# A change to a kernel

A Trainium2 kernel in raw Bass. Each change is traced through the code before it is run; then its result is given, and at the end why.

## The inputs

From the reference program:

~~~python
kernel_name = 'mk_conv_preact_d4_conv_nchw512_r2_907f02'
~~~

The reference program's inputs, by name, type and shape:

~~~text
x: float32 [16, 256, 32, 32]
L0_conv_w: float32 [256, 256]
L0_conv_bias: float32 [256]
L1_conv_w_v: float32 [32, 32, 8]
L1_conv_w1: float32 [16, 32, 8]
L1_conv_gn_gamma: float32 [128]
L1_conv_gn_beta: float32 [128]
L1_conv_w2: float32 [18, 16]
L1_conv_b2: float32 [18]
L2_conv_dw_w: float32 [256, 1, 3, 3]
L2_conv_dw_b: float32 [256]
L2_conv_bn1_g: float32 [256]
L2_conv_bn1_b: float32 [256]
L2_conv_bn1_m: float32 [256]
L2_conv_bn1_v: float32 [256]
L2_conv_pw_w: float32 [256, 256, 1, 1]
L2_conv_pw_b: float32 [256]
L2_conv_bn2_g: float32 [256]
L2_conv_bn2_b: float32 [256]
L2_conv_bn2_m: float32 [256]
L2_conv_bn2_v: float32 [256]
L3_conv_dw_w: float32 [256, 1, 3, 3]
L3_conv_dw_b: float32 [256]
L3_conv_ln_g: float32 [256]
L3_conv_ln_b: float32 [256]
L3_conv_off_w: float32 [256, 288]
L3_conv_off_b: float32 [288]
L3_conv_mask_w: float32 [256, 144]
L3_conv_mask_b: float32 [144]
L3_conv_in_w: float32 [256, 256]
L3_conv_in_b: float32 [256]
L3_conv_out_w: float32 [256, 256]
L3_conv_out_b: float32 [256]
~~~

## The kernel

This version passes the check below. Parts that the changes do not touch are left out, as marked.

~~~python
from contextlib import ExitStack
from itertools import accumulate, count
import concourse.bass as bass
import numpy as np
from concourse import mybir
F32 = mybir.dt.float32
I32 = mybir.dt.int32
ALU = mybir.AluOpType
ACT = mybir.ActivationFunctionType
AX = mybir.AxisListType
P = 128
B, C, H, W = 16, 256, 32, 32
K = C // P
N = H * W
HALF = N // 2
HR = H // 2
TILES = N // P
# ... lines 18 to 20 left out
TAPS = 9
G = 16
CG = C // G
OM = G * 3 * TAPS
TG = TILES * G
REACH = 3
E = 2 * REACH + 1
R = REACH + 1
D = 2 * R + 1
# ... lines 30 to 35 left out
HG = JB * G
QROWS = H // 4
Q = QROWS * W
XB, XP = 2, 16
YI, YB = 4, 8
QB = QROWS // YI
REACHED = YI + 2 * R
RUN = G * YI
RUNS = REACHED * RUN
SPAN = REACHED * BW
# ... lines 46 to 51 stand in the diff
SAVED = 3
POINTS = TAPS * TG
TOP = 16
UNSET = 1000
FAR = 4096
LEAD = 3
END = 1 << 30
STEP = {"gn0": -LEAD, "L0": 3}
for _name, _after, _steps in (("L1", "L0", 16), ("dyn", "L1", 9), ("L2", "dyn", 11), ("pw", "L2", 9), ("L3", "pw", 4),
                              ("ln", "L3", 11), ("om", "ln", 5), ("sparse", "om", 8), ("end", "sparse", 4)):
# ... lines 62 to 70 stand in the diff
FIRST_BAND_AT = STEP["om"] + 6
SAMPLE_AT = [STEP["L1"] + 1.1, STEP["L2"] + 2, STEP["L3"] + 2, STEP["om"] + 5]
SECOND_AT = [STEP["L1"] + 6.5, STEP["L2"] + 3, STEP["L3"] + 3, STEP["om"] + 6]
EVICT_AT = [(STEP["L1"] + 3.5, STEP["L1"] + 8.3), (STEP["L2"] + 3.1, STEP["L2"] + 4.5), (STEP["L3"] + 3.1, STEP["L3"] + 5.2),
            (STEP["om"] + 5.6, STEP["om"] + 8)]
PROJECT_AT = [STEP["dyn"] + 1.5, STEP["L2"] + 5.5, STEP["L3"] + 5.6, STEP["om"] + 8.5]
RESULT_AT = [STEP["dyn"] + 3.1, STEP["pw"], STEP["ln"] - 1, STEP["end"]]
POINTERS_AT, PLACES_AT, VALUES_AT, TURNED_AT, MIXED_AT = (STEP["L0"] + i for i in (1.5, 4.5, 8.5, 9.5, 11.5))
def merged(*streams):
    at = [next(stream, END) for stream in streams]
# ... lines 81 to 83 left out
        at[i] = next(streams[i], END)
def weave(*streams):
    at = [next(stream, END) for stream in streams]
    while min(at) < END:
        i = at.index(min(at))
        at[i] = next(streams[i], END)
COLS = {}
_at = 0
# ... lines 92 to 98 stand in the diff
WTS = {}
_at = 0
for _name, _n in (("w0", C), ("wv", C), ("w1", P), ("pw", C), ("in_w", C), ("om_w", OM), ("out_w", C)):
    WTS[_name] = (_at, _n)
# ... lines 103 to 105 left out
_at = 0
for _name, _n in (("ident", P), ("group8", P), ("mean256", P), ("code", TG), ("tap_code", TAPS), ("earlier", P), ("pixel_code", Q), ("place", TOP), ("ones", TOP), ("group_code", G), ("floor_scale", 5), ("table_at", 3),
                  ("row_at", 2), ("step_scale", 2), ("step_shift", 2), ("partition", TOP), ("minus_e", E),
                  ("half", 2), ("eps", 1)):
# ... lines 110 to 116 stand in the diff
            return ctx.enter_context(nc.sbuf_tensor(name, shape, dt))
        def sem(name):
            return ctx.enter_context(nc.semaphore(name))
        def dram(name, shape):
            return nc.dram_tensor(name, shape, F32, kind="Internal").ap()
        img_dram = dram("img_dram", [B, PADH, PADW, C])
        taps_dram = dram("taps_dram", [2, YB, REACHED, ROW])
        om_dram = dram("om_dram", [B, 3, P, POINTS])
        om_now = [dram(f"om_now_{i}", [3, P, POINTS]) for i in range(2)]
        keys_dram = dram("keys_dram", [B, P, POINTS])
# ... lines 127 to 140 stand in the diff
        om = sb("om", [P, 3, TAPS, TG])
        hatx = sb("hatx", [P, E, TAPS, HG])
        haty = sb("haty", [P, E, TAPS, HG])
        spread = sb("spread", [P, 2, 3, E, HG])
        partial = sb("partial", [P, 3 * E * HG + RING * RUNS])
        band = sb("band", [P, QB, JB, SLOTS, G, YI])
        near = sb("near", [P, JB, C])
# ... lines 148 to 154 left out
        small = sb("small", [P, 64])
# ... lines 156 to 160 left out
        zeros = sb("zeros", [P, P])
# ... lines 162 to 169 left out
        acc = work[:, 0:K * N].rearrange("p (k n) -> p k n", k=K)
# ... lines 171 to 188 left out
        def col(name, i=0, n=1):
            return cols[:, COLS[name][0] + i:COLS[name][0] + i + n]
        def wt(name, k, a=0, n=None):
# ... lines 192 to 197 stand in the diff
        s_zero = sem("s_border_zeroed")
        s_zeroed_dram = sem("s_dram_zeroed")
        s_vset = sem("s_vector_setup")
# ... lines 201 to 207 left out
        s_norm = sem("s_normed")
        s_q = sem("s_q_psum")
# ... lines 210 to 219 left out
        s_t1 = sem("s_t_psum")
        s_tsc = sem("s_t_scale")
        s_tr = sem("s_t_relu")
# ... lines 223 to 239 stand in the diff
        s_dw3 = sem("s_depthwise3_done")
        s_mean = sem("s_ln_mean_psum")
        s_cent = sem("s_ln_centered")
# ... lines 243 to 261 left out
        s_omd = sem("s_offsets_and_mask_in_dram")
# ... lines 263 to 292 left out
        s_s = sem("s_sampled_psum")
        s_samp = sem("s_sampled_sbuf")
        s_chunk = sem("s_x_and_sparse_quarter_loaded")
# ... lines 296 to 302 stand in the diff
        def bank(b, n=512, at=0):
# ... lines 304 to 309 stand in the diff
            if value > 0:
                eng.wait_ge(semaphore, value)
        def slot_of(n):
            return n % SAVED, n // SAVED + 1
        ticks = count()
        def wait_apart(eng, semaphore, value):
            eng.wait_ge(semaphore, value)
            if eng is nc.gpsimd:
# ... lines 318 to 330 left out
        def _(sp):
            def load_x(f):
                if f > 0:
                    slot, uses = slot_of(f - 1)
                    sp.wait_ge(s_xmidw[slot], uses * 16)
                sp.dma_start(x[:, :, :], x_in[bass.ds(f, 1)].rearrange("o (k p) n -> p (o k) n", p=P))\
                    .then_inc(s_x, 16)
            load_x(0)
            sp.dma_start(cst[:, :], consts_in).then_inc(s_load, 16)
            sp.dma_start(cols[:, :], cols_in).then_inc(s_load, 16)
            sp.dma_start(rows[:, :], rows_in).then_inc(s_load, 16)
# ... lines 342 to 347 stand in the diff
            flat = img_dram.rearrange("s y x c -> (s y x c)").rearrange("(p n) -> p n", p=P)
            total = B * PIXELS * C // P
            fills = 0
            for a in range(0, total, width):
                n = min(width, total - a)
                sp.dma_start(flat[:, a:a + n], blank[:, 0:n]).then_inc(s_zeroed_dram, 16)
                fills += 1
            flat = taps_dram.rearrange("s b r n -> (s b r n)").rearrange("(p n) -> p n", p=P)
            total = 2 * YB * REACHED * ROW // P
            for a in range(0, total, width):
                n = min(width, total - a)
                sp.dma_start(flat[:, a:a + n], blank[:, 0:n]).then_inc(s_zeroed_dram, 16)
                fills += 1
            def load_band(n, quarter):
                wait(sp, s_s, 2 * (4 * n + quarter))
# ... lines 363 to 371 left out
            def side(f):
                yield STEP["L3"] + 1
                slot, uses = slot_of(f)
                sp.wait_ge(s_xmid, f + 1)
                sp.dma_start(xmid_dram[slot], xflat).then_inc(s_xmidw[slot], 16)
                yield STEP["L3"] + 8
                if f == 0:
                    sp.wait_ge(s_zeroed_dram, 16 * fills)
                for t in range(TILES):
                    if t % 2 == 0:
                        yield STEP["L3"] + 8 + t // 2
                    sp.wait_ge(s_xprs, f * TILES + t + 1)
# ... lines 384 to 388 left out
                sp.wait_ge(s_keys, f + 1)
                sp.dma_start(keys_dram[f], keys[:, :]).then_inc(s_omd, 16)
                for c in range(3):
                    table = mout[:, :] if c == 2 else om[:, c, :, :].rearrange("p m a -> p (m a)")
                    sp.dma_start(om_now[f % 2][c], table).then_inc(s_omd, 16)
                    sp.dma_start(om_dram[f, c], table).then_inc(s_omd, 16)
            def taps(n):
                yield STEP["gn0"]
                wait(sp, s_bl, PHASE_LOADS * 4 * (n - 1))
                for u in range(UNITS):
                    yield SUM_AT[u] + 0.4
                    half, dx = u // D, u % D - R
                    r = (n * UNITS + u) % RING
                    sp.wait_ge(s_wrow, n * UNITS + u + 1)
                    first, last = max(0, -dx - half * XP), min(XP, W - dx - half * XP)
                    seen = half * XP + first + dx
                    for b in range(YB):
                        to = taps_dram[n % 2, b]
                        cells = bass.AP(to.tensor, to.offset + seen // BW * BLOCK + seen % BW * CELL + (seen % BW - dx + R) * RUN,
                                        [[CELL + RUN, last - first], [ROW, REACHED], [1, RUN]])
                        sp.dma_start(cells, ring[b * XP + first:b * XP + last, r, :].rearrange("p (r c) -> p r c", r=REACHED))\
                            .then_inc(s_w2[r], 16)
                yield FIRST_BAND_AT
                for r in range(RING):
                    sp.wait_ge(s_w2[r], 16 * YB * ROWS_A_SLOT * (n + 1))
                slot, uses = slot_of(n)
                sp.wait_ge(s_imgw[slot], uses * 16 * TILES)
                load_band(n, 0)
            def sample(n):
                slot, uses = slot_of(n)
                for quarter in range(4):
# ... lines 420 to 422 left out
                    wait(sp, s_stored, 16 * k)
                    sp.wait_ge(s_xmidw[slot], uses * 16)
# ... lines 425 to 430 left out
                    sp.wait_ge(s_res, k + 1)
# ... lines 432 to 434 left out
            sp.wait_ge(s_stored, batches * 4 * 16)
            sp.wait_ge(s_more, 1)
        @block.tensor
        def _(pe):
            pe.wait_ge(s_load, 16 * N_LOAD)
            pe.wait_ge(s_zero, 6)
            def group_stats(stat, c):
                pe.wait_ge(s_gstat, stat)
                pe.matmul(bank(7, c), cst_("group8"), small[:, 0:c], start=True, stop=True).then_inc(s_gsum, 1)
            def product(b, w, t, signal):
                for k in range(K):
                    mm = pe.matmul(bank(b), w(k), t(k), start=(k == 0), stop=(k == K - 1))
                mm.then_inc(signal, 1)
            def half_of(t3, h):
                return lambda k: t3[:, k, h * HALF:(h + 1) * HALF]
            def side(f):
# ... lines 451 to 459 stand in the diff
                    for t in (2 * j, 2 * j + 1):
                        for k in range(K):
                            mm = pe.transpose(bank(4 + j, P, (t % 2) * C + k * P), q[:, k, t * P:(t + 1) * P], ident)
                    mm.then_inc(s_qt, 1)
                yield STEP["L0"] + 6
                pe.wait_ge(s_qta, f * 4 + 4)
                for k in range(K):
                    for t in range(TILES):
                        mm = pe.matmul(bank(4, C, k * C), qT[:, t, k * P:(k + 1) * P], qT[:, t, :],
# ... lines 469 to 471 left out
                mm.then_inc(s_sc, 1)
                yield STEP["L0"] + 11
                pe.wait_ge(s_e, f * 2 + 2)
                for d in range(K):
                    for k in range(K):
                        mm = pe.transpose(bank(5, P, d * C + k * P), e[:, k, d * P:(d + 1) * P], ident)
                mm.then_inc(s_et, 1)
                yield STEP["L0"] + 13
                pe.wait_ge(s_ets, f + 1)
                for j in range(4):
                    product(4 + j, lambda d: et[:, d, j // 2 * P:(j // 2 + 1) * P], half_of(q, j % 2), s_att)
                    yield STEP["L0"] + 14 + j // 2
# ... lines 484 to 502 stand in the diff
                    half, tap, h = i // (2 * TAPS), i // 2 % TAPS, i % 2
                    if i >= 4:
                        pe.wait_ge(s_wu, f * 2 * K * TAPS + i - 3)
                    pe.matmul(bank(4 + i % 4), w2x[:, half, tap, :], tr[:, h * HALF:(h + 1) * HALF],
                              start=True, stop=True).then_inc(s_w, 1)
                    if i % 4 == 3:
# ... lines 509 to 534 stand in the diff
                pe.wait_ge(s_sq, f * 2 + 2)
                for h in range(2):
                    product(4 + h, lambda k: cst_("mean256"), half_of(acc, h), s_lvar)
                yield STEP["om"]
                pe.wait_ge(s_gelu, f * 2 + 2)
                for t in range(TILES):
                    if t >= 4:
                        pe.wait_ge(s_oms, f * TILES + t - 3)
                    for k in range(K):
                        mm = pe.matmul(bank(4 + t % 4, OM), acc[:, k, t * P:(t + 1) * P], wt("om_w", k),
                                       start=(k == 0), stop=(k == K - 1))
                    mm.then_inc(s_om, 1)
                    yield STEP["om"] + (t + 1) // 2
                yield STEP["sparse"] + 1
                wait(pe, s_res, 4 * (f - 2) + 3)
# ... lines 550 to 555 stand in the diff
            def point_list(way, turn):
                pe.wait_ge(s_ranked[way], turn + 1)
                for j in range(TOP):
                    mm = pe.matmul(bank(2, 2, 8), ranked[:, j, :], tops[:, :, j], start=(j == 0), stop=(j == TOP - 1))
                mm.then_inc(s_list[way], 1)
            def turn_values(way, turn):
                pe.wait_ge(s_val[way], turn + 1)
                for k in range(K):
                    mm = pe.transpose(bank(3, FOUND, k * FOUND), value[:, k * P:(k + 1) * P], ident)
                mm.then_inc(s_vt[way], 1)
            def mix_values(way, turn):
                pe.wait_ge(s_vts[way], turn + 1)
                for k in range(K):
                    mm = pe.matmul(bank(2, C, 256), valueT[:, k, :], wt("out_w", k), start=(k == 0), stop=(k == K - 1))
                mm.then_inc(s_u[way], 1)
# ... lines 571 to 577 left out
            def rows_of_weights(n):
                for u in range(UNITS):
# ... lines 580 to 582 left out
                    wait(pe, s_wrow, at)
                    parts = spread[:, at % 2, :, :, :].rearrange("p j e a -> p j (e a)")
                    inner = (D - 2) * HG
                    pe.matmul(bank(1, inner), ident, parts[:, 1, :], start=True, stop=False)
                    pe.matmul(bank(1, inner - HG), ident, parts[:, 0, HG:E * HG], start=False, stop=False)
                    pe.matmul(bank(1, inner - HG, HG), ident, parts[:, 2, 0:inner - HG], start=False, stop=True).then_inc(s_sum, 1)
            def taps(n):
                yield from merged(far_points(n), rows_of_weights(n))
            def sample(n):
                for quarter in range(4):
                    at = 4 * n + quarter
                    for part in range(2):
                        yield (SAMPLE_AT, SECOND_AT)[part][quarter]
                        wait(pe, s_samp, 2 * at + part)
# ... lines 597 to 601 left out
                        for c in range(2):
                            for j in range(JB):
                                a, z = R if j == 0 else 0, SLOTS - R if j == JB - 1 else SLOTS
                                for s in range(4):
# ... lines 606 to 608 left out
                                    mm = pe.matmul(o, near[:, j, g * CG:(g + 1) * CG], band[:, :, j, a:z, g, :],
                                                   start=(c == 0 and j == 0), stop=(j == JB - 1), skip_group_check=True)
                        mm.then_inc(s_s, 1)
# ... lines 612 to 614 left out
                    wait(pe, s_res, at - 1)
                    for half in range(2):
# ... lines 617 to 619 left out
                        mm = pe.matmul(o, mixed[:, n % 2, half * P:(half + 1) * P], onehot[:, :], start=False, stop=True)
                    mm.then_inc(s_o, 1)
            run(side, taps, sample)
            pe.wait_ge(s_total, batches)
            pe.wait_ge(s_res, 4 * batches)
            pe.matmul(bank(2, batches), cst_("mean256")[0:1, :], more_row[0:1, :], start=True, stop=True).then_inc(s_totals, 1)
            pe.wait_ge(s_runs, 2)
            first = pe.value_load(runs_i[0:1, 0:1], min_val=0, max_val=1 << 20)
            end = pe.value_load(runs_i[0:1, 1:2], min_val=0, max_val=1 << 20)
            with pe.Fori(first, end) as it:
# ... lines 630 to 635 left out
                for k in range(K):
                    for h in range(2):
                        if k:
                            pe.wait_ge(s_new, it * 2 * K + h + 1)
                        pe.matmul(bank(2 + h), value[:, k * P:(k + 1) * P], more_at[:, h * HALF:(h + 1) * HALF],
                                  start=True, stop=True).then_inc(s_part, 1)
        @block.vector
# ... lines 643 to 649 stand in the diff
            vec.memset(red[:, :], 0.0).then_inc(s_zero, 1)
            vec.memset(ring, 0.0).then_inc(s_zero, 1)
            ve.wait_ge(s_zero, 7)
            ve.wait_ge(s_load, 16 * N_LOAD)
            for i, bn in enumerate(("bn1", "bn2")):
                vec.tensor_scalar(col(bn + "_v", 0, K), col(bn + "_v", 0, K), BN_EPS, None, ALU.add)\
# ... lines 656 to 672 left out
            ve.wait_ge(s_zero, 6)
            chain, weights_chain = [0], [0]
            def link(ins):
                chain[0] += 1
                ins.then_inc(s_v, 1)
                ve.wait_ge(s_v, chain[0])
            def build(ins):
                weights_chain[0] += 1
                ins.then_inc(s_wb, 1)
                return weights_chain[0]
            def side(f):
                def moments(src, c, stat, start):
                    for k in range(c):
                        for h in range(2):
                            last = vec.bn_stats(stats[:, k, h, :], src(k, h))
                    link(last)
                    for k in range(c):
                        last = vec.bn_aggr(small[:, 2 * k:2 * k + 2], stats[:, k, :, :].rearrange("p a b -> p (a b)"))
# ... lines 691 to 693 left out
                    vec.tensor_tensor(var, var, small[:, 8:8 + c], ALU.add).then_inc(s_gstat, 1)
                    yield start + 2
                    ve.wait_ge(s_gsum, stat)
                    link(vec.tensor_copy(small[:, 12:12 + 2 * c], bank(7, 2 * c)))
                    mean, msq = small[:, 12:12 + 2 * c:2], small[:, 13:12 + 2 * c:2]
                    vec.tensor_scalar(small[:, 52:52 + c], mean, -1.0, None, ALU.mult)
                    link(vec.tensor_tensor(small[:, 20:20 + c], mean, mean, ALU.mult))
                    link(vec.tensor_tensor(small[:, 24:24 + c], msq, small[:, 20:20 + c], ALU.subtract))
                    vec.tensor_scalar(small[:, 24:24 + c], small[:, 24:24 + c], GN_EPS, None, ALU.add)\
# ... lines 703 to 722 stand in the diff
                yield STEP["L0"] + 10
                ve.wait_ge(s_sc, f + 1)
                vec.tensor_reduce(small[:, 32:34], bank(4).rearrange("p (m d) -> p m d", m=K), AX.X, ALU.max,
# ... lines 726 to 728 left out
                link(vec.reciprocal(small[:, 36:38], small[:, 34:36]))
                for j in range(4):
# ... lines 731 to 733 left out
                    last = vec.scalar_tensor_tensor(out=o, in0=bank(4 + j), scalar=small[:, 36 + j // 2:37 + j // 2],
                                                    in1=o, op0=ALU.mult, op1=ALU.add)
                last.then_inc(s_x1, 1)
# ... lines 737 to 740 left out
                ve.wait_ge(s_t1, f * 2 + 2)
# ... lines 742 to 746 left out
                vec.tensor_tensor(small[:, 41:42], col("t_beta"), small[:, 42:43], ALU.subtract).then_inc(s_tsc, 1)
# ... lines 748 to 751 left out
                for i in range(K * TAPS * 2):
                    half, tap, h = i // (2 * TAPS), i // 2 % TAPS, i % 2
                    if i % 4 == 0:
                        yield STEP["dyn"] + i // 4 + 1
                    wait(ve, s_v, summed)
# ... lines 757 to 763 left out
                    if h == 1 and tap > 0:
                        ve.wait_ge(s_wu, f * 2 * K * TAPS + i + 1)
                        o = acc[:, half, :]
                        chain[0] += 1
                        summed = chain[0]
                        vec.tensor_tensor(o, o, work[:, 3 * N:4 * N], ALU.add).then_inc(s_v, 1)
                yield STEP["dyn"] + 10
                ve.wait_ge(s_v, summed)
# ... lines 772 to 782 stand in the diff
                for k in range(K):
                    vec.tensor_scalar(pwm[:, k, :], wt("pw", k), small[:, 46 + k:47 + k], None, ALU.mult)\
                        .then_inc(s_pwm, 1)
                yield STEP["pw"] + 3
                ve.wait_ge(s_h2, f * 4 + 4)
                for k in range(K):
                    last = vec.tensor_reduce(small[:, 48 + k:49 + k], acc[:, k, :], AX.X, ALU.max)
                link(last)
                link(vec.tensor_scalar(small[:, 50:52], small[:, 48:50], PW_THRESH, None, ALU.is_ge))
                for k in range(K):
                    last = vec.scalar_tensor_tensor(out=x[:, k, :], in0=acc[:, k, :], scalar=small[:, 50 + k:51 + k],
                                                    in1=x[:, k, :], op0=ALU.mult, op1=ALU.add)
                last.then_inc(s_xmid, 1)
# ... lines 796 to 808 stand in the diff
                ve.wait_ge(s_mean, f * 2 + 2)
                for k in range(K):
                    for h in range(2):
                        o = q[:, k, h * HALF:(h + 1) * HALF]
                        last = vec.tensor_tensor(o, o, bank(4 + h), ALU.subtract)
                    last.then_inc(s_cent, 1)
                yield STEP["ln"] + 4
# ... lines 816 to 819 left out
                wait(ve, s_hx, 2 * f)
                wait(ve, s_hy, 2 * f)
                for t in range(TILES):
                    yield STEP["om"] + (t + 1) // 2
                    ve.wait_ge(s_om, f * TILES + t + 1)
                    at = t * G
                    vec.tensor_tensor(om[:, :, :, at:at + G].rearrange("p c m g -> p (c m) g"),
                                      bank(4 + t % 4, OM).rearrange("p (c g) -> p c g", g=G),
                                      rows[:, C:C + OM].rearrange("p (c g) -> p c g", g=G), ALU.add).then_inc(s_oms, 1)
                yield STEP["om"] + 5
                ve.wait_ge(s_oms, f * TILES + TILES)
# ... lines 831 to 844 left out
                wait(ve, s_omd, f * 112)
# ... lines 846 to 850 left out
                vec.tensor_tensor(mask, mask, mout[:, :], ALU.subtract).then_inc(s_keys, 1)
# ... lines 852 to 857 left out
            tap, cell, across, block, side_of = (floored[:, i:i + 1] for i in range(5))
# ... lines 859 to 862 left out
            turn, image, old_limit, offset = (rs[:, i:i + 1] for i in range(124, 128))
# ... lines 864 to 913 left out
            def pixels_at(way, turn, then):
# ... lines 915 to 924 left out
                inner, outer = cornerw[:, 2:4], cornerw[:, 0:2]
# ... lines 926 to 987 left out
            def rows_of_weights(n):
                for u in range(UNITS):
                    yield BUILD_AT[u]
                    half, dx = u // D, u % D - R
# ... lines 992 to 1013 left out
            def taps(n):
                yield from merged(far_points(n), rows_of_weights(n))
            def sample(n):
                for quarter in range(4):
# ... lines 1018 to 1025 left out
                    for half in range(2):
                        last = vec.scalar_tensor_tensor(out=res[:, half, :], in0=bank(2 + quarter % 2, Q, half * Q),
# ... lines 1028 to 1038 left out
            first = ve.value_load(runs_i[0:1, 0:1], min_val=0, max_val=1 << 20)
            end = ve.value_load(runs_i[0:1, 1:2], min_val=0, max_val=1 << 20)
            link(vec.tensor_copy(small[:, 60:61], cst_("eps")))
            with ve.Fori(first, end) as it:
# ... lines 1043 to 1072 left out
                for quarter in range(4):
                    last = vec.tensor_scalar(more_at[:, quarter * Q:(quarter + 1) * Q], cst_("pixel_code"), float(quarter * Q), lin,
                                             ALU.add, ALU.is_equal)
                last.then_inc(s_onehot, 1)
                keep_turned(1, it)
                ve.wait_ge(s_u[1], it + 1)
                vec.tensor_copy(value, bank(2, C, 256)).then_inc(s_us[1], 1)
# ... lines 1080 to 1090 left out
        def _(ac):
            act = nc.scalar
            ac.wait_ge(s_load, 16 * N_LOAD)
            ac.wait_ge(s_vset, 12)
            absolutes = [0]
            def hats(n, half):
                wait(ac, s_wb, n * BUILT[-1] + (BUILT[D - 1] if half else 0))
                for c, hat, signal in ((0, hatx, s_hx), (1, haty, s_hy)):
                    for i in range(E):
                        absolutes[0] += 1
                        act.activation(hat[:, i, :, :], om[:, c, :, half * HG:(half + 1) * HG], ACT.Abs,
                                       bias=cst_("minus_e")[:, i:i + 1]).then_inc(s_a, 1)
                    ac.wait_ge(s_a, absolutes[0])
                    flat = hat[:, :, :, :].rearrange("p e m a -> p (e m a)")
                    act.activation(flat, flat, ACT.Relu, bias=1.0, scale=-1.0).then_inc(signal, 1)
            def side(f):
# ... lines 1107 to 1121 stand in the diff
                    ac.wait_ge(s_q, f * 4 + j + 1)
                    act.activation(q[:, j // 2, j % 2 * HALF:(j % 2 + 1) * HALF], bank(4 + j), ACT.Identity,
                                   bias=col("q_bias", j // 2)).then_inc(s_qs, 1)
                yield STEP["L0"] + 5
                for j in range(4):
                    ac.wait_ge(s_qt, f * 4 + j + 1)
                    act.activation(qT[:, 2 * j:2 * j + 2, :].rearrange("p t c -> p (t c)"), bank(4 + j), ACT.Copy)\
                        .then_inc(s_qta, 1)
                yield STEP["L0"] + 10
                ac.wait_ge(s_mx, f + 1)
                for k in range(K):
                    act.activation(e[:, k, :], bank(4, C, k * C), ACT.Exp, bias=small[:, 32 + k:33 + k],
                                   accum_out=small[:, 34 + k:35 + k]).then_inc(s_e, 1)
                yield STEP["L0"] + 12
                ac.wait_ge(s_et, f + 1)
                act.activation(et[:, :, :].rearrange("p k n -> p (k n)"), bank(5), ACT.Copy).then_inc(s_ets, 1)
                yield from group_norm(1, STEP["L1"])
                yield STEP["L1"] + 6
                ac.wait_ge(s_xvz, f + 1)
                def keep_xv(j, b):
                    ac.wait_ge(s_xv, f * 4 + j + 1)
                    act.activation(rows_of(xvp, j // 2, j % 2), bank(b).rearrange("p (h w) -> p h w", w=W),
                                   ACT.Copy).then_inc(s_xvs, 1)
# ... lines 1145 to 1149 left out
                ac.wait_ge(s_tsc, f + 1)
                act.activation(tr, ps[:, 4:6, :].rearrange("p b n -> p (b n)"), ACT.Relu, bias=small[:, 41:42],
                               scale=small[:, 40:41]).then_inc(s_tr, 1)
# ... lines 1153 to 1176 stand in the diff
                yield STEP["ln"] + 3
                for h in range(2):
                    ac.wait_ge(s_lvar, f * 2 + h + 1)
                    act.activation(tr[:, h * HALF:(h + 1) * HALF], bank(4 + h), ACT.Sqrt, bias=cst_("eps"))\
                        .then_inc(s_sd, 1)
                yield STEP["ln"] + 4
                for k in range(K):
                    ac.wait_ge(s_xhat, f * 2 + k + 1)
                    for xb in range(XB):
                        last = act.activation(acc[:, k, xb * HALF:(xb + 1) * HALF].rearrange("p (i b x) -> p b i x", i=YI, b=YB),
                                              q[:, k, :].rearrange("p (b i c x) -> p b i c x", b=YB, i=YI, c=XB)[:, :, :, xb, :],
                                              ACT.Gelu, bias=col("ln_b", k), scale=col("ln_g", k))
                    last.then_inc(s_gelu, 1)
                yield STEP["om"] + 6
                wait(ac, s_omd, f * 112)
                ac.wait_ge(s_msub, f + 1)
                mask = om[:, 2, :, :].rearrange("p m a -> p (m a)")
                act.activation(mask, mask, ACT.Exp).then_inc(s_mexp, 1)
                for c, o in enumerate((mout, keys)):
                    act.activation(o[:, :], om[:, c, :, :].rearrange("p m a -> p (m a)"), ACT.Abs).then_inc(s_abs, 1)
                yield STEP["om"] + 7
                ac.wait_ge(s_keys, f + 1)
                act.activation(qx[:, POINTS:2 * POINTS], keys[:, :], ACT.Sign, accum_out=runs[:, 0:1]).then_inc(s_counted, 1)
# ... lines 1200 to 1204 left out
            def rows_of_weights(n):
                for u in range(UNITS):
# ... lines 1207 to 1209 left out
                    wait(ac, s_w2[r], 16 * YB * (at // RING))
                    ac.wait_ge(s_sum, at + 1)
# ... lines 1212 to 1216 left out
                    act.activation(bass.AP(o.tensor, o.offset + RUN, [list(o.ap[0]), [RUN, D - 2]] + skew),
                                   bank(1, (D - 2) * HG).rearrange("p (d i g) -> p d i g", d=D - 2, i=YI), ACT.Copy).then_inc(s_wrow, 1)
            def taps(n):
                yield from merged(second_hats(n), rows_of_weights(n))
# ... lines 1221 to 1231 left out
        def _(po):
# ... lines 1233 to 1282 left out
            def taps(n):
                slot, uses = slot_of(n)
                yield POINTERS_AT
                po.wait_ge(s_omd, (n + 1) * 112)
                po.wait_ge(s_ptr[0], n + 1)
                gather_table(om_now[n % 2].rearrange("c p (n o) -> (c p n) o", o=1), s_got[0])
                yield PLACES_AT
                po.wait_ge(s_imgw[slot], uses * 16 * TILES)
                po.wait_ge(s_idx[0], n + 1)
                gather_pixels(s_gd[0])
# ... lines 1293 to 1300 left out
            first = po.value_load(runs_i[0:1, 0:1], min_val=0, max_val=1 << 20)
# ... lines 1302 to 1356 left out
def lay_out(inp):
# ... lines 1358 to 1374 left out
    w2 = a["L1_conv_w2"].reshape(K, TAPS, P // 8)
    w2x = np.zeros((P // 8, 8, K, TAPS, P // 8, 8), np.float32)
    for g in range(8):
        for c in range(P // 8):
            w2x[:, g, :, :, c, g] = w2[:, perm[g], :].transpose(2, 0, 1)
    b2 = a["L1_conv_b2"].reshape(K, TAPS)[:, perm]
# ... lines 1381 to 1392 stand in the diff
            c[f"{bn}_{v}"] = two(a[f"L2_conv_{bn}_{v}"])
# ... lines 1394 to 1399 stand in the diff
def kernel(**inputs):
# ... lines 1401 to 1407 stand in the diff
    r = run(nc, [arrays], core_ids=[0])
    return r.results[0]["out"].reshape(B, C, H, W)
~~~

## The check

Each version is built for the chip and then run in the instruction-level simulator with its race detector on. The run must end, and the outputs must be finite and agree with the reference within bounds. A version can fail by a data race, a semaphore race, a deadlock, NaN or inf, wrong values, a read of memory that it has not written, or a refusal by the build. The simulator fills memory that was never written with NaN and refuses most reads of bytes that still belong to an earlier tile. The race detector takes semaphore waits and drains, with what follows from them, as order. Queue order serves between TensorE's matmuls and transposes, except in the row-tile case below; on another engine it does not order a compute instruction's write after an earlier compute instruction's read, whatever the distance. It also counts as data races, when nothing orders them, two engines on one PSUM bank and 32-partition quadrant, reads included; two matmuls from different row tiles of one tiling mode into one bank and quadrant; and two Pool instructions in which different Q7 cores both read or both write the same 16 partitions, the cores being counted from each operand's start partition. A wait on an engine's compute instruction covers its earlier compute instructions. Most reads of SBUF or PSUM bytes last written under another tensor's name are refused, padding included.

## Change 1, to the kernel above

~~~diff
--- before.py
+++ after.py
@@ -46,6 +46,12 @@
 CELL = SLOTS * RUN
 BLOCK = BW * (CELL + RUN)
 ROW = JB * BLOCK
+PITCH = W + 1
+SHIFT = H * PITCH
+NORMED = SHIFT + 2
+QUAD = P // 4
+ROW_TAPS = (1, 0, 2)
+HALVES = (1, 0)
 PAIR = C + CG
 FOUND = P
 RING = 2
@@ -62,9 +68,10 @@
     STEP[_name] = STEP[_after] + _steps
 UNITS = 2 * D
 BUILD_AT = [STEP["gn0"] + 2.3] + [STEP["L0"] + i for i in (1, 2, 4, 6, 8, 11)] + [STEP["L1"] + 4.5, STEP["dyn"] + 0.2] \
-    + [STEP["L2"] + 3.5, STEP["pw"] + 1, STEP["pw"] + 2, STEP["L3"] + 3.5, STEP["ln"], STEP["ln"] + 2, STEP["ln"] + 3,
-       STEP["om"] - 0.1, STEP["om"] + 4]
-SUM_AT = [at + 1.6 for at in BUILD_AT]
+    + [STEP["L2"] + 3.5, STEP["L2"] + 4, STEP["L2"] + 4.5, STEP["L2"] + 5, STEP["pw"] + 1, STEP["L3"] + 3.5, STEP["L3"] + 6,
+       STEP["L3"] + 7, STEP["ln"] + 2]
+SUM_AT = [at + 1.6 for at in BUILD_AT[:9]] + [STEP["L2"] + 4.6, STEP["L2"] + 4.8, STEP["L2"] + 5.5, STEP["L2"] + 6.5, STEP["pw"] + 2.6,
+    STEP["L3"] + 5.1, STEP["L3"] + 7, STEP["L3"] + 8.2, STEP["ln"] + 3.6]
 TAPS_NEAR = [[i for i in range(3) if abs(u % D - R - (i - 1)) <= REACH] for u in range(UNITS)]
 BUILT = list(accumulate(2 * len(near) - 1 + (u % D == 0) for u, near in enumerate(TAPS_NEAR)))
 SECOND_HATS_AT = STEP["dyn"] + 1
@@ -92,7 +99,7 @@
 for _name, _n in (("q_bias", K), ("dw2_b", K), ("bn1_g", K), ("bn1_b", K), ("bn1_m", K), ("bn1_v", K),
                   ("pw_b", K), ("bn2_g", K), ("bn2_b", K), ("bn2_m", K), ("bn2_v", K), ("dw3_b", K),
                   ("ln_g", K), ("ln_b", K), ("out_b", K), ("t_gamma", 1), ("t_beta", 1),
-                  ("dw2", K * TAPS), ("dw3", K * TAPS), ("b2", K * TAPS)):
+                  ("b2", K * TAPS)):
     COLS[_name] = (_at, _n)
     _at += _n
 NCOLS = _at
@@ -110,7 +117,7 @@
     CST[_name] = (_at, _n)
     _at += _n
 NCST = _at
-def build(nc, x_in, weights_in, wout_in, w2x_in, cols_in, rows_in, consts_in, out, batches=B):
+def build(nc, x_in, weights_in, wout_in, wdw_in, w2x_in, cols_in, rows_in, consts_in, out, batches=B):
     ctx = ExitStack()
     with ctx:
         def sb(name, shape, dt=F32):
@@ -127,14 +134,15 @@
         xmid_dram = dram("xmid_dram", [SAVED, P, K * N])
         wts = sb("wts", [P, K, NWTS])
         wout = sb("wout", [P, 4, C])
+        wdw = sb("wdw", [P, 2, K * 4, 3, QUAD])
         w2x = sb("w2x", [P, K, TAPS, P])
         cols = sb("cols", [P, NCOLS])
         rows = sb("rows", [P, C + OM])
         cst = sb("cst", [P, NCST])
         x = sb("x", [P, K, N])
-        xp = sb("xp", [P, K, H + 2, W + 2])
+        xp = sb("xp", [P, K, NORMED])
         qx = sb("qx", [P, K * (H + 2) * (W + 2)])
-        work = sb("work", [P, 4 * N])
+        work = sb("work", [P, 4 * SHIFT])
         big = sb("big", [P, TILES, C])
         keys = sb("keys", [P, TAPS * TG])
         mout = sb("mout", [P, TAPS * TG])
@@ -192,6 +200,7 @@
             s, m = WTS[name]
             return wts[:, k, s + a:s + a + (m if n is None else n)]
         ident = cst_("ident")
+        flat = big[:, TILES // 2:, :].rearrange("p t c -> p (t c)").rearrange("p (k n) -> p k n", k=K)
         ps = ctx.enter_context(nc.psum_tensor("ps", [P, 8, 512], F32))
         s_load = sem("s_weights_loaded")
         s_x = sem("s_x_loaded")
@@ -223,17 +232,17 @@
         s_xv = sem("s_xv_psum")
         s_xvs = sem("s_xv_sbuf")
         s_xvz = sem("s_xv_border_zeroed")
-        s_dw0 = sem("s_depthwise_first_tap")
+        s_rep = [sem(f"s_shifted_copies_{i}") for i in range(K)]
+        s_dwp = sem("s_depthwise_psum")
+        s_flat = sem("s_normed_unbordered")
         s_w = sem("s_kernel_psum")
         s_wu = sem("s_kernel_used")
-        s_dw = sem("s_depthwise_done")
         s_h = sem("s_h_relu")
         s_pwm = sem("s_pruned_pointwise_weights")
         s_pw = sem("s_pointwise_psum")
         s_h2 = sem("s_h2_relu")
         s_xmid = sem("s_x_before_layer_3")
         s_xmidw = [sem(f"s_x_before_layer_3_in_dram_{i}") for i in range(SAVED)]
-        s_flat = sem("s_normed_unbordered")
         s_xpr = sem("s_xproj_psum")
         s_xprs = sem("s_xproj_sbuf")
         s_imgw = [sem(f"s_img_in_dram_{i}") for i in range(SAVED)]
@@ -296,7 +305,8 @@
         s_o = sem("s_out_psum")
         s_res = sem("s_x_final")
         s_stored = sem("s_x_stored")
-        N_LOAD = 6
+        N_LOAD = 7
+        COPIES = 16 * 3 * 4
         PHASE_LOADS = 16 * (QB * JB + JB)
         ROWS_A_SLOT = UNITS // RING
         block = ctx.enter_context(nc.Block())
@@ -304,6 +314,12 @@
             return ps[:, b, at:at + n]
         def rows_of(t3, k, half):
             return t3[:, k, 1 + half * HR:1 + (half + 1) * HR, 1:1 + W]
+        def inner(k, r0=0, nr=H):
+            return xp[:, k, 1:1 + SHIFT].rearrange("p (h w) -> p h w", w=PITCH)[:, r0:r0 + nr, 0:W]
+        def copies(k, j):
+            if k == 0:
+                return work[:, j * SHIFT:(j + 1) * SHIFT]
+            return (qx[:, 0:SHIFT], qx[:, SHIFT:2 * SHIFT], keys[:, 0:SHIFT], mout[:, 0:SHIFT])[j]
         def shifted(t3, k, i, j, r0=0, nr=H):
             return t3[:, k, r0 + i:r0 + i + nr, j:j + W]
         def wait(eng, semaphore, value):
@@ -342,6 +358,7 @@
             sp.dma_start(wts[:, :, :], weights_in.rearrange("k p n -> p k n")).then_inc(s_load, 16)
             sp.dma_start(w2x[:, :, :, :].rearrange("p k t n -> p (k t n)"), w2x_in).then_inc(s_load, 16)
             sp.dma_start(wout[:, :, :].rearrange("p g n -> p (g n)"), wout_in).then_inc(s_load, 16)
+            sp.dma_start(wdw[:, :, :, :, :].rearrange("p s g i n -> p (s g i n)"), wdw_in).then_inc(s_load, 16)
             sp.wait_ge(s_zero, 1)
             blank = band[:, :, :, :, :, :].rearrange("p b j s g i -> p (b j s g i)")
             width = QB * JB * CELL
@@ -451,9 +468,9 @@
                 yield STEP["gn0"] + 2
                 group_stats(f * 5 + 1, 4)
                 yield STEP["L0"]
-                pe.wait_ge(s_norm, f * 4 + 1)
+                pe.wait_ge(s_norm, f * 8 + 2)
                 for j in range(4):
-                    product(4 + j, lambda k: wt("w0", k, j // 2 * P, P), lambda k: rows_of(xp, k, j % 2), s_q)
+                    product(4 + j, lambda k: wt("w0", k, j // 2 * P, P), lambda k: inner(k, j % 2 * HR, HR), s_q)
                     yield STEP["L0"] + 1 + j
                 pe.wait_ge(s_qs, f * 4 + 4)
                 for j in range(4):
@@ -484,19 +501,19 @@
                 yield STEP["L1"] + 1
                 group_stats(f * 5 + 2, 4)
                 yield STEP["L1"] + 4
-                pe.wait_ge(s_norm, f * 4 + 2)
+                pe.wait_ge(s_norm, f * 8 + 4)
                 for h in range(2):
-                    product(4 + h, lambda k: wt("w1", k), lambda k: rows_of(xp, k, h), s_t1)
+                    product(4 + h, lambda k: wt("w1", k), lambda k: inner(k, h * HR, HR), s_t1)
                 for h in range(2):
                     yield STEP["L1"] + 5
-                    product(6 + h, lambda k: wt("wv", k, 0, P), lambda k: rows_of(xp, k, h), s_xv)
+                    product(6 + h, lambda k: wt("wv", k, 0, P), lambda k: inner(k, h * HR, HR), s_xv)
                 yield STEP["L1"] + 6
                 pe.wait_ge(s_xvs, f * 4 + 2)
                 group_stats(f * 5 + 3, 2)
-                product(6, lambda k: wt("wv", k, P, P), lambda k: rows_of(xp, k, 0), s_xv)
+                product(6, lambda k: wt("wv", k, P, P), lambda k: inner(k, 0, HR), s_xv)
                 yield STEP["L1"] + 8
                 pe.wait_ge(s_tr, f + 1)
-                product(4, lambda k: wt("wv", k, P, P), lambda k: rows_of(xp, k, 1), s_xv)
+                product(4, lambda k: wt("wv", k, P, P), lambda k: inner(k, HR, HR), s_xv)
                 yield STEP["dyn"]
                 pe.wait_ge(s_xvs, f * 4 + 4)
                 for i in range(K * TAPS * 2):
@@ -509,26 +526,31 @@
                         yield STEP["dyn"] + i // 4 + 1
                 yield STEP["L2"] + 1
                 group_stats(f * 5 + 4, 4)
+                for turn, k in enumerate(HALVES):
+                    yield STEP["L2"] + 5 + turn
+                    depthwise(f, 0, k)
                 yield STEP["pw"]
-                pe.wait_ge(s_h, f * 2 + 2)
+                pe.wait_ge(s_h, f * 4 + 4)
                 pe.wait_ge(s_pwm, f * 2 + 2)
                 for j in range(4):
                     product(4 + j, lambda k: pwm[:, k, j // 2 * P:(j // 2 + 1) * P], half_of(q, j % 2), s_pw)
                     yield STEP["pw"] + j // 2 + 1
                 yield STEP["L3"] + 1
                 group_stats(f * 5 + 5, 4)
-                yield STEP["L3"] + 5
-                pe.wait_ge(s_flat, f * 2 + 2)
+                yield STEP["L3"] + 4
                 for t in range(TILES):
+                    pe.wait_ge(s_flat, f * 4 + t // 4 * 2 + 2)
                     for k in range(K):
-                        mm = pe.matmul(bank(4 + t // 2, C, t % 2 * C), acc[:, k, t * P:(t + 1) * P],
+                        mm = pe.matmul(bank(4 + t // 2, C, t % 2 * C), flat[:, k, t % 4 * P:(t % 4 + 1) * P],
                                        wt("in_w", k), start=(k == 0), stop=(k == K - 1))
                     if t % 2:
                         mm.then_inc(s_xpr, 1)
-                        yield STEP["L3"] + 6 + t // 2
+                for turn, k in enumerate(HALVES):
+                    yield STEP["L3"] + 6 + 2 * turn
+                    pe.wait_ge(s_xprs, f * TILES + 4 * turn + 4)
+                    depthwise(f, 1, k)
                 yield STEP["ln"]
-                pe.wait_ge(s_xprs, f * TILES + TILES)
-                pe.wait_ge(s_dw3, f * 2 + 2)
+                pe.wait_ge(s_dw3, f * 4 + 4)
                 for h in range(2):
                     product(4 + h, lambda k: cst_("mean256"), half_of(q, h), s_mean)
                 yield STEP["ln"] + 2
@@ -550,6 +572,19 @@
                 first_ranks(0, f)
                 pe.wait_ge(s_counted, f + 1)
                 pe.matmul(ps[0:1, 2, 16:16 + P], runs[:, 0:1], ident, start=True, stop=True).then_inc(s_row, 1)
+            def depthwise(f, stage, k):
+                pe.wait_ge(s_rep[k], (2 * f + stage + 1) * COPIES)
+                for h in range(2):
+                    b = 4 + 2 * HALVES.index(k) + h
+                    for i in ROW_TAPS:
+                        first, last = max(h * HR, 1 - i), min((h + 1) * HR, H + 1 - i)
+                        for j in range(4):
+                            rows_in = copies(k, j)[0:3 * QUAD].rearrange("p (h w) -> p h w", w=PITCH)
+                            o = ps[j * QUAD:(j + 1) * QUAD, b, (first - h * HR) * W:(last - h * HR) * W]
+                            mm = pe.matmul(o.rearrange("p (h w) -> p h w", w=W), wdw[0:3 * QUAD, stage, k * 4 + j, i, :],
+                                           rows_in[:, first + i - 1:last + i - 1, 0:W],
+                                           start=(i == ROW_TAPS[0]), stop=(i == ROW_TAPS[-1]), skip_group_check=True)
+                    mm.then_inc(s_dwp, 1)
             def first_ranks(way, turn):
                 pe.wait_ge(s_cnt[way], turn + 1)
                 pe.matmul(bank(2, 1), cst_("earlier"), rs[:, 16:17], start=True, stop=True).then_inc(s_base[way], 1)
@@ -643,7 +678,7 @@
         def _(ve):
             vec = nc.vector
             vec.memset(band[:, :, :, :, :, :], 0.0).then_inc(s_zero, 1)
-            vec.memset(xp[:, :, :, :], 0.0).then_inc(s_zero, 1)
+            vec.memset(xp[:, :, :], 0.0).then_inc(s_zero, 1)
             vec.memset(spread[:, :, :, :, :], 0.0).then_inc(s_zero, 1)
             vec.memset(rs[:, :], 0.0).then_inc(s_zero, 1)
             vec.memset(zeros[:, :], 0.0).then_inc(s_zero, 1)
@@ -703,20 +738,6 @@
                         .then_inc(s_var, 1)
                 def group_norm(stat, start):
                     yield from moments(lambda k, h: x[:, k, h * HALF:(h + 1) * HALF], K, stat, start)
-                def depthwise(dst, w, start, before):
-                    ve.wait_ge(s_dw0, before + 2)
-                    for tap in range(1, TAPS):
-                        for k in range(K):
-                            o = dst[:, k, :].rearrange("p (h w) -> p h w", h=H)
-                            last = vec.scalar_tensor_tensor(out=o, in0=shifted(xp, k, tap // 3, tap % 3),
-                                                            scalar=col(w, k * TAPS + tap), in1=o,
-                                                            op0=ALU.mult, op1=ALU.add)
-                            if tap == TAPS - 1:
-                                last.then_inc(s_dw if w == "dw2" else s_dw3, 1)
-                            else:
-                                link(last)
-                        if tap % 2 == 0:
-                            yield start + tap // 2
                 yield STEP["gn0"]
                 ve.wait_ge(s_x, f * 16 + 16)
                 yield from group_norm(f * 5 + 1, STEP["gn0"])
@@ -772,11 +793,9 @@
                 link(vec.tensor_tensor(xflat, xflat, work[:, 0:K * N], ALU.add))
                 yield STEP["L2"]
                 yield from group_norm(f * 5 + 4, STEP["L2"])
-                yield STEP["L2"] + 4
-                yield from depthwise(acc, "dw2", STEP["L2"] + 4, f * 4)
                 yield STEP["pw"] - 1
-                ve.wait_ge(s_h, f * 2 + 2)
-                for k in range(K):
+                for turn, k in enumerate(HALVES):
+                    ve.wait_ge(s_h, f * 4 + 2 * turn + 2)
                     last = vec.tensor_reduce(small[:, 44 + k:45 + k], q[:, k, :], AX.X, ALU.max)
                 link(last)
                 link(vec.tensor_scalar(small[:, 46:48], small[:, 44:46], DW_THRESH, None, ALU.is_ge))
@@ -796,13 +815,10 @@
                 ve.wait_ge(s_xmid, f + 1)
                 yield STEP["L3"]
                 yield from group_norm(f * 5 + 5, STEP["L3"])
-                yield STEP["L3"] + 4
-                yield from depthwise(q, "dw3", STEP["L3"] + 4, f * 4 + 2)
+                yield STEP["L3"] + 5
                 for t in range(TILES):
-                    if t % 4 == 0:
-                        yield STEP["L3"] + 8 + t // 4
                     if t % 2 == 0:
-                        ve.wait_ge(s_xpr, f * 4 + t // 2 + 1)
+                        ve.wait_ge(s_xpr, f * 4 + (t // 2 + 1 if t < 4 else 4))
                     vec.tensor_tensor(big[:, t, :], bank(4 + t // 2, C, t % 2 * C), rows[:, 0:C], ALU.add)\
                         .then_inc(s_xprs, 1)
                 yield STEP["ln"] + 1
@@ -1107,15 +1123,18 @@
                 def group_norm(i, start):
                     yield start + 3
                     ac.wait_ge(s_rstd, f * 9 + (2, 4, 7, 9)[i])
-                    for k in range(K):
-                        last = act.activation(xp[:, k, 1:1 + H, 1:1 + W], x[:, k, :].rearrange("p (h w) -> p h w", h=H),
-                                              ACT.Identity, bias=small[:, 54 + k:55 + k], scale=small[:, 28 + k:29 + k])
-                    last.then_inc(s_norm, 1)
-                def first_tap(dst, w, bias, i):
-                    ac.wait_ge(s_norm, f * 4 + i)
-                    for k in range(K):
-                        act.activation(dst[:, k, :].rearrange("p (h w) -> p h w", h=H), shifted(xp, k, 0, 0), ACT.Identity,
-                                       bias=0.0 if bias is None else col(bias, k), scale=col(w, k * TAPS)).then_inc(s_dw0, 1)
+                    for k in HALVES:
+                        act.activation(inner(k), x[:, k, :].rearrange("p (h w) -> p h w", h=H),
+                                       ACT.Identity, bias=small[:, 54 + k:55 + k], scale=small[:, 28 + k:29 + k])\
+                            .then_inc(s_norm, 1)
+                def replicate(i, turns):
+                    for turn in turns:
+                        k = HALVES[turn]
+                        ac.wait_ge(s_norm, f * 8 + 2 * i + turn + 1)
+                        for j in range(4):
+                            for dx in range(3):
+                                ac.dma_start(copies(k, j)[dx * QUAD:(dx + 1) * QUAD, :],
+                                             xp[j * QUAD:(j + 1) * QUAD, k, dx:dx + SHIFT]).then_inc(s_rep[k], 16)
                 yield from group_norm(0, STEP["gn0"] - 1)
                 for j in range(4):
                     yield STEP["L0"] + 1 + j
@@ -1153,24 +1172,35 @@
                 yield STEP["dyn"]
                 keep_xv(3, 4)
                 yield from group_norm(2, STEP["L2"])
-                first_tap(acc, "dw2", None, 3)
-                yield STEP["pw"] - 2
-                for k in range(K):
-                    ac.wait_ge(s_dw, f * 2 + k + 1)
-                    act.activation(q[:, k, :], acc[:, k, :], ACT.Relu, bias=col("dw2_b", k), scale=col("bn1_g", k))\
-                        .then_inc(s_h, 1)
+                wait(ac, s_omd, f * 112)
+                replicate(2, (0, 1))
+                for turn, k in enumerate(HALVES):
+                    yield STEP["L2"] + 5.1 + turn
+                    for h in range(2):
+                        ac.wait_ge(s_dwp, f * 8 + (h + 3 if turn else 2))
+                        act.activation(q[:, k, h * HALF:(h + 1) * HALF], bank(4 + 2 * turn + h), ACT.Relu,
+                                       bias=col("dw2_b", k), scale=col("bn1_g", k)).then_inc(s_h, 1)
                 for j in range(4):
                     yield STEP["pw"] + 1 + j // 2
                     ac.wait_ge(s_pw, f * 4 + j + 1)
                     act.activation(acc[:, j // 2, j % 2 * HALF:(j % 2 + 1) * HALF], bank(4 + j), ACT.Relu,
                                    bias=col("pw_b", j // 2), scale=col("bn2_g", j // 2)).then_inc(s_h2, 1)
                 yield from group_norm(3, STEP["L3"])
-                first_tap(q, "dw3", "dw3_b", 4)
-                for k in range(K):
-                    act.activation(acc[:, k, :].rearrange("p (h w) -> p h w", h=H), xp[:, k, 1:1 + H, 1:1 + W], ACT.Copy)\
-                        .then_inc(s_flat, 1)
+                for turn in range(2):
+                    yield STEP["L3"] + 3 + turn
+                    replicate(3, (turn,))
+                    ac.wait_ge(s_norm, f * 8 + 8)
+                    wait(ac, s_xpr, f * 4 + 2 * turn)
+                    for k in range(K):
+                        act.activation(flat[:, k, :].rearrange("p (h w) -> p h w", w=W), inner(k, turn * HR, HR), ACT.Copy)\
+                            .then_inc(s_flat, 1)
+                for turn, k in enumerate(HALVES):
+                    yield STEP["L3"] + 6.1 + 2 * turn
+                    for h in range(2):
+                        ac.wait_ge(s_dwp, f * 8 + 4 + (h + 3 if turn else 2))
+                        act.activation(q[:, k, h * HALF:(h + 1) * HALF], bank(4 + 2 * turn + h), ACT.Identity,
+                                       bias=col("dw3_b", k)).then_inc(s_dw3, 1)
                 yield STEP["ln"] + 1
-                ac.wait_ge(s_xpr, f * 4 + 4)
                 for k in range(K):
                     ac.wait_ge(s_cent, f * 2 + k + 1)
                     act.activation(acc[:, k, :], q[:, k, :], ACT.Square).then_inc(s_sq, 1)
@@ -1381,12 +1411,14 @@
     b2 = np.tile(b2.transpose(1, 0, 2).reshape(8, K * TAPS), (P // 8, 1))
     def two(v):
         return v.reshape(K, P).T
-    def taps(w):
-        return w.reshape(K, P, TAPS).transpose(1, 0, 2).reshape(P, K * TAPS)
+    wdw = np.zeros((4, QUAD, 2, K * 4, 3, QUAD), np.float32)
+    for stage, w in enumerate((a["L2_conv_dw_w"], a["L3_conv_dw_w"])):
+        for c in range(QUAD):
+            wdw[:3, c, stage, :, :, c] = w.reshape(K * 4, QUAD, 3, 3)[:, c].transpose(2, 0, 1)
     c = {"q_bias": two(a["L0_conv_bias"]), "dw2_b": two(a["L2_conv_dw_b"]), "pw_b": two(a["L2_conv_pw_b"]),
          "dw3_b": two(a["L3_conv_dw_b"]), "ln_g": two(a["L3_conv_ln_g"]), "ln_b": two(a["L3_conv_ln_b"]),
          "out_b": two(a["L3_conv_out_b"]), "t_gamma": a["L1_conv_gn_gamma"].reshape(P, 1),
-         "t_beta": a["L1_conv_gn_beta"].reshape(P, 1), "dw2": taps(a["L2_conv_dw_w"]), "dw3": taps(a["L3_conv_dw_w"]),
+         "t_beta": a["L1_conv_gn_beta"].reshape(P, 1),
          "b2": b2}
     for bn in ("bn1", "bn2"):
         for v in "gbmv":
@@ -1394,6 +1426,7 @@
     cols = np.concatenate([c[name] for name in COLS], 1)
     rows = np.tile(np.concatenate([a["L3_conv_in_b"], om_b])[None], (P, 1))
     arrays = {"x_in": a["x"].reshape(B, C, N), "weights_in": weights, "wout_in": wout.reshape(P, 4 * C),
+              "wdw_in": wdw.reshape(P, 2 * K * 4 * 3 * QUAD),
               "w2x_in": w2x.reshape(P, K * TAPS * P),
               "cols_in": cols, "rows_in": rows, "consts_in": consts()}
     return {k: np.ascontiguousarray(v) for k, v in arrays.items()}
@@ -1401,7 +1434,7 @@
     import concourse.bacc as bacc
     from concourse.bass_utils import run_bass_kernel_spmd as run
     arrays = lay_out(inputs)
-    nc = bacc.Bacc("TRN2", target_bir_lowering=False, num_devices=1)
+    nc = bacc.Bacc("TRN2", target_bir_lowering=False, num_devices=1, dynamic_dma_scratch_size=8192)
     args = {k: nc.dram_tensor(k, v.shape, F32, kind="ExternalInput").ap() for k, v in arrays.items()}
     out = nc.dram_tensor("out", (B, C, N), F32, kind="ExternalOutput").ap()
     build(nc, out=out, **args)
~~~

### Trace

1. The hunks, in order.
- Constants: PITCH 33, SHIFT 1056, NORMED 1058, QUAD 32, ROW_TAPS, HALVES.
- `BUILD_AT`/`SUM_AT`: units 9 to 17 rescheduled.
- `dw2`/`dw3` leave `cols`; `wdw` arrives; `xp` becomes [P, 2, 1058]; `work` becomes 4*SHIFT wide.
- `flat` is the upper half of `big`. `s_rep`, `s_dwp` replace `s_dw0`, `s_dw`; N_LOAD 7; `inner`, `copies`.
- SP: one more load.
- PE: `s_norm` counts; depthwise matmuls in banks 4 to 7; xproj reads `flat`.
- Vector: depthwise removed; `s_h` and `s_xpr` waits changed.
- ACT: norm per k, `replicate` DMAs, `flat` copies, evictions into `q`.
- Host: `wdw` packing; DMA scratch 8192.

2. Layout. `inner` puts pixel (h, w) at 1 + 33h + w. The copy for dx starts at `dx`, so its cell 33h + w holds column w + dx - 1. With w=0, dx=0, h=1 it reads index 33, which is 1 + 32, the unused column of row 0. With w=31, dx=2, h=31 it reads 1056, the unused column of row 31. Those cells are never written by the norm, only by `vec.memset(xp[:, :, :], 0.0)`. The largest slice end is 2 + 1056 = 1058 = NORMED, so nothing leaves the tensor.

3. Weights. `w.reshape(8, 32, 3, 3)[:, c].transpose(2, 0, 1)` has order (dx, group, dy), as the destination `wdw[:3, c, stage, :, :, c]` has. Partition dx*32 + c matches `copies(k, j)[dx * QUAD:...]`, and group `k * 4 + j` is channel k*128 + j*32 + c. Both operands use partitions 0:96, so the unwritten-by-DMA partitions 96 to 127 are not read.

4. Rows. For h=0: i=1 covers 0..16, i=0 covers 1..16 reading 0..15, i=2 covers 0..16 reading 1..17. For h=1: i=0 reads 15..31, and i=2 covers 16..31 reading 17..32. Does a start flag spoil another column tile? ROW_TAPS begins with 1, covering all 512 columns, and each j writes its own quadrant. The Trainium skill's PSUM page says `first_mm` clears the bank only on the quadrants written, and groups in different quadrants are independent. All four j use row tile 0, so there is no row-tile conflict. One output is 512 fp32, one bank.

5. Copy counts. Each `replicate` turn issues 4*3 DMAs of 16, which is 192 = COPIES. PE waits `(2 * f + stage + 1) * COPIES`: 192 and 384 for f=0, 6144 for the last. Can stage 1 increments satisfy stage 0's wait early? Stage 1 is issued on ACT after its `s_dwp` waits of stage 0, and PE signalled those only after the stage 0 total. Only full totals are used, as the Trainium skill's DMA page demands.

6. Norm counts. `s_norm` is 8 a frame: PE waits +2 and +4; `replicate(2, ...)` waits +5 and +6, `replicate(3, ...)` +7 and +8. HALVES makes k=1 the first in each. ACT waits on its own semaphore before the DMA reads `xp`. Rewriting `xp` at L3 follows `s_dwp`, hence the L2 copies have finished reading; the next frame's rewrite follows the L3 `s_dwp` waits.

7. Destinations in `keys` and `mout`. Could the previous frame's stores still be reading? SP issues keys plus two for each of three tables: 7*16 = 112, and ACT has `wait(ac, s_omd, f * 112)`. The earlier Sign read on ACT is covered by the `s_norm` wait on a later ACT instruction. Later `Abs` writes come after `s_dwp` and `s_dw3`. The hidden Vector readers of these tables are ordered as far as printed lines show by the vector results feeding the norm.

8. `work` and `qx`. The definition of `q` is in a left-out line; the condition `(h + 3 if turn else 2)` is what an overlap with `qx` would need: turn 0 waits for both halves of k=1 before writing `q`. Turn 1 writes after copies of k=0 in `work` only. `acc` is rewritten in pw after `s_dwp` f*8+4, and at ln after f*8+8. L3 copies into `qx` follow ACT's `s_pw` +4, so PE's reads of `q` are over; `work`'s `acc` was read by Vector before x, whose moments feed the norm. No unguarded overwrite appears here.

9. `flat` and `big`. Upper tiles 4..7 hold 1024 floats = 2*512, half an image. ACT turn 1 waits `s_xpr` f*4+2, so PE has read tiles 0..3. Vector writes tiles 4..7 only at `f * 4 + (... else 4)`, after PE's last read. What of SP still storing the last frame's `big`? Pool waits `s_imgw` for that frame at PLACES_AT, L0+4.5, and its gather feeds Vector well before L3; the carrying lines are left out in part, so this rests on the visible `po.wait_ge(s_imgw[slot], uses * 16 * TILES)`.

10. PSUM. L3: xproj uses banks 4..7 after `s_flat`, which follows ACT's `s_h2` reads. Depthwise k=1 writes 4, 5 after `s_xprs` +4 (Vector has read tiles 0..3); k=0 writes 6, 7 after +8. `ln` waits `s_dw3` f*4+4. L2: the norm chain follows Vector's bank 7 read and all kernel uses; `pw` waits `s_h` f*4+4. Evictions wait `s_dwp`: turn 0 for both its banks, turn 1 per bank.

11. Deadlock. Steps: L2=39, pw=48, L3=52, ln=63. Both tables have 18 rising entries. With `spread` in two slots, build 11 at 43.5 may need sum 9 at PE 43.6; PE's work before 43.6 needs nothing later on Vector. Sum 10 at 43.8 needs ACT's copy of unit 9, whose yield is left out; SP ships it at 44.0, and ACT's blocking depthwise wait is at 44.1. L3: PE 56 needs ACT 55 and 56, which need only `s_xpr` from that PE loop; Vector 57 serves PE 58; ACT 58.1 follows. No cycle is seen.

12. Names and space. `flat` and `inner` are reassigned only as locals inside `hats`, SP's function, `rows_of_weights` and `pixels_at`. N_LOAD 7 matches cst, cols, rows, wts, w2x, wout, wdw. Growth: wdw 6144 + work 512 - xp 784 - cols 144 = 5728 bytes, against 8192 freed by the scratch setting. The smaller scratch could tighten Pool's descriptor ring; no printed line gives its need.

13. Weighing. No fault was followed to a failure. The riskiest access is the DMA copies over `qx`, `keys`, `mout` and `work`, closed by `wait(ac, s_omd, f * 112)` and the `s_dwp` waits. What remains is the left-out yields, aliases and Pool ring. The forecast is a pass.

Verdict before the run: it passes the check (chance of passing: 79 in 100).

### Result

The version passed the check. It also gave the right result on a Trainium2 chip.

## Why change 1 passed

A near version failed with a data race:

~~~text
RaceCondition: Single-core race (core 0)
READ(xp) without proper synchronization with prior op WRITE(xp) which is Activation instruction #56, but this READ is only synchronized with Activation instructions through #55.
Prior Instruction I-27283 : ACT Activation out=[dt.float32@xp_set+1:[[2116, 128], [33, 32], [1, 32]]] in=[dt.float32@x_set:[[2048, 128], [1, 1024]], dt.float32@small_set+54:[[64, 128], [1, 1]], dt.float32@small_set+28:[[64, 128], [1, 1]], 0] func=ActivationFunctionType.Identity  update:S[s_normed]++1
[cut]
~~~

From that version to this one:

~~~diff
--- before.py
+++ after.py
@@ -1188,5 +1188,7 @@
                 yield from group_norm(3, STEP["L3"])
                 for turn in range(2):
+                    yield STEP["L3"] + 3 + turn
                     replicate(3, (turn,))
+                    ac.wait_ge(s_norm, f * 8 + 8)
                     wait(ac, s_xpr, f * 4 + 2 * turn)
                     for k in range(K):
~~~

The easiest place to break is the `flat` copy loop on the Scalar engine. `HALVES = (1, 0)` normalises k=1 first and k=0 second, each with its own `s_norm` increment. In turn 0, `replicate(3, (turn,))` waits only for `f * 8 + 2 * i + turn + 1`, that is f*8+7: k=1 alone. The following `act.activation(flat[...], inner(k, turn * HR, HR), ACT.Copy)` runs for both k, so it also reads k=0, the last write of `group_norm(3, ...)`. `ac.wait_ge(s_norm, f * 8 + 8)` orders that read.

The near version lacks this line. Its message names the k=0 norm as the prior write: `xp_set+1`, input `small_set+54` and `small_set+28`, the k=0 columns. The read is "only synchronized with Activation instructions through #55", while the write is #56. That fits a wait at +7 exactly. The reader is not printed; turn 0's DMAs read only k=1, so it is the first `flat` copy, which reads k=0. The added `yield` moves work between streams and orders no memory.

The rule comes from the check: outside TensorE, only waits and drains order, even on one engine. The Trainium skill's VectorE page measures stale same-engine reads, on ScalarE for an accumulator output used as the next `scale`. The near version on a chip is not run.

The trace in hindsight. The forecast was right. Step 6 came nearest: it recounts `replicate(3, ...)` at "+7 and +8", but follows only the DMA reads of `xp`. The `flat` copies read both k after the +7 wait, and the trace never quotes `ac.wait_ge(s_norm, f * 8 + 8)`, so the risk that sank the near version was not closed. Step 13 named the DMA destinations as riskiest instead.

Steps 5, 10 and 11 recount correctly (192, 384, 6144; 43.6, 44.0, 44.1). Steps 7, 8, 9 and 11 rested partly on left-out lines, and step 8 on a guess about `q`. The pass settles for this run the doubts on aliases, stream order and the smaller DMA scratch.

To carry over. When one engine's completion signal is split into one per half, check every later reader on that same engine, not only the DMAs and other engines: a reader of both halves needs a wait that covers the last half's instruction, or an explicit drain.
